# A change to a kernel

A Trainium2 kernel in raw Bass. Each change is traced through the code before it is run; then its result is given, and at the end why.

## The inputs

The reference program's inputs, by name, type and shape:

~~~text
L0_attn_x: float32 [32, 256, 128]
L0_attn_W_in: float32 [512, 128]
L0_attn_conv_w: float32 [256, 1, 4]
L0_attn_conv_b: float32 [256]
L0_attn_W_x: float32 [288, 256]
L0_attn_W_dt: float32 [256, 256]
L0_attn_b_dt: float32 [256]
L0_attn_A_log: float32 [256, 16]
L0_attn_D: float32 [256]
L0_attn_W_out: float32 [128, 256]
L0_ffn_w_gate: float32 [128, 8]
L0_ffn_w1: float32 [8, 128, 256]
L0_ffn_w3: float32 [8, 128, 256]
L0_ffn_w2: float32 [8, 256, 128]
~~~

## The kernel

This version passes the check below. Parts that the changes do not touch are left out, as marked.

~~~python
import concourse.bass as bass
from concourse import mybir
from contextlib import ExitStack
F32 = mybir.dt.float32
F32R = mybir.dt.float32r
I32 = mybir.dt.int32
U32 = mybir.dt.uint32
ALU = mybir.AluOpType
ACT = mybir.ActivationFunctionType
AX_X = mybir.AxisListType.X
P = 128
BATCH, SEQ, D = 32, 256, 128
TOKENS = BATCH * SEQ
TILES = TOKENS // P
GROUP = 512
GROUPS = TOKENS // GROUP
GT = GROUP // P
SPG = GROUP // SEQ
INNER, STATE, TAPS = 256, 16, 4
HALVES = INNER // P
EXPERTS, HID, TOP_K = 8, 256, 2
SLOTS = 512
PAIRS = TOKENS * TOP_K
MOE_TILES = (PAIRS + EXPERTS * (SLOTS - 1)) // SLOTS
EPS = 1e-5
QUARTERS = 4
FILLED = 16 * 2 * GT
QT = TILES // QUARTERS
OWN, SHARE, HOME = D, D + 2, D + 4
ROW = D + 5
STEPS_A = 11
EXP_CAP = 40.0
SLOT3 = 3
REGION = TOKENS + SLOTS
CHUNKS = ((0, 1), (1, 1), (2, 2))
SETUP_AT = (5, 7, 9)
ROWS_V = (0, 1, 2, 3, 14, 15)
ROWS_A = tuple(g for g in range(GROUPS) if g not in ROWS_V)
RANKS_AT = (3, 11, 15)
ROOTS_AT = {6: 2, 8: 3}
BLOCK = 2 * GT
BLOCKS = TILES // BLOCK
SUMS = (6, 7, 0, 1, 2, 3, 4, 5)
EARLY = (6, 7)
STORES = (0, 1, 2, 3, 4, 5, 6, 7)
OUTS = 4
CHAIN = 7
def block_kernel(nc, x, W_in, conv_w, conv_b, W_x, W_dt, b_dt, A_log, D_skip, W_out,
                 w_gate, w1, w3, w2, out):
    xs_dram = nc.dram_tensor("moe_in", (EXPERTS * REGION, ROW), F32, kind="Internal").ap()
    yt_dram = nc.dram_tensor("moe_out", (PAIRS, D), F32, kind="Internal").ap()
    ctx = ExitStack()
    with ctx:
        def sb(name, shape, dt=F32):
            return ctx.enter_context(nc.sbuf_tensor(name, shape, dt))
        def pb(name):
            return ctx.enter_context(nc.psum_tensor(name, [P, 2 * GROUP], F32))
        def sem(name):
            return ctx.enter_context(nc.semaphore(name))
        xacc = sb("xacc", [P, TILES, D])
        xnT = sb("xnT", [P, TOKENS])
        xn = sb("xn", [P, TILES * ROW])
        xn_row = xn[:, :].rearrange("p (t r) -> p t r", r=ROW)
        WinT = sb("WinT", [P, 2 * INNER])
        Wc = sb("Wc", [P, HALVES, INNER])
        WgB = sb("WgB", [P, 4, P])
        WoT = sb("WoT", [P, HALVES, D])
        cw = sb("cw", [P, HALVES, TAPS])
        cb = sb("cb", [P, HALVES])
        bdt = sb("bdt", [P, HALVES])
        dsk = sb("dsk", [P, HALVES])
        dsk8 = sb("dsk8", [P, HALVES])
        wg = sb("wg", [P, EXPERTS])
        ident = sb("ident", [P, P])
        slot_u = sb("slot_u", [P, TOP_K, TILES], U32)
        eid_i = sb("eid_i", [P, MOE_TILES], I32)
        src_i = sb("src_i", [P, MOE_TILES], I32)
        dst_u = sb("dst_u", [P, MOE_TILES, GT], U32)
        pad_i = sb("pad_i", [P, EXPERTS], I32)
        nbdt = sb("nbdt", [P, HALVES])
        bdt05 = sb("bdt05", [P, HALVES])
        chosen = sb("chosen", [P, TOP_K, TILES, EXPERTS])
        sf = sb("sf", [P, TOP_K, TILES])
        zrow = sb("zrow", [P, 1, ROW])
        tile_r = sb("tile_r", [P, MOE_TILES])
        mine = sb("mine", [P, GT, TOP_K])
        part = sb("part", [P, GT, TOP_K])
        slot_p = sb("slot_p", [P, 2, GT])
        acc = sb("acc", [P, HALVES, GROUP])
        xc = sb("xc", [P, SLOT3, HALVES, GROUP])
        sz = sb("sz", [P, SLOT3, HALVES, GROUP])
        ebuf = sb("ebuf", [P, HALVES, GROUP])
        th = sb("th", [P, HALVES, GROUP])
        al = sb("al", [P, HALVES, GROUP])
        gbuf = sb("gbuf", [P, HALVES, GROUP])
        hbuf = sb("hbuf", [P, HALVES, GROUP])
        ybuf = sb("ybuf", [P, HALVES, GROUP])
        y2 = sb("y2", [P, HALVES, GROUP])
        thg = sb("thg", [P, SLOT3, 2, GROUP])
        whi = sb("whi", [P, 2, 2 * HID], F32R)
        wlo = sb("wlo", [P, 2, 2 * HID], F32R)
        xhi = sb("xhi", [P, 2, SLOTS], F32R)
        xlo = sb("xlo", [P, 2, SLOTS], F32R)
        def in_xn(at, n):
            return xn[:, at:at + n]
        w13 = [in_xn(512 * b, 512) for b in range(2)]
        w2b = [in_xn(1024 + 256 * b, 256) for b in range(2)]
        xs = [in_xn(1536 + GT * ROW * b, GT * ROW).rearrange("p (j r) -> p j r", j=GT) for b in range(2)]
        sil = in_xn(2600, 1024)
        hid = [in_xn(3624 + 1024 * b, 1024) for b in range(2)]
        yo = [in_xn(5672 + 512 * b, 512).rearrange("p (j d) -> p j d", j=GT) for b in range(OUTS)]
        def flat(t):
            return t.rearrange("p a b -> p (a b)")
        win_raw = flat(acc[:, :, :])[:, 0:512].rearrange("p (a b) -> p a b", a=4)
        wdt_raw = flat(acc[:, :, :])[:, 512:1024].rearrange("p (a b) -> p a b", a=2)
        wx_raw = flat(ebuf[:, :, :])[:, 0:512].rearrange("p (a b) -> p a b", a=2)
        wxB = ebuf[0:STATE, 1, 0:256]
        wxC = ebuf[0:STATE, 1, 256:512]
        wo_raw = flat(th[:, :, :])[:, 0:256]
        wdtT = flat(th[:, :, :])[:, 512:1024].rearrange("p (a b) -> p a b", a=2)
        inv16 = th[0:STATE, 0, 256:256 + P]
        ones_pp = flat(al[:, :, :])[:, 0:128]
        tri = flat(al[:, :, :])[:, 128:256]
        iot = flat(al[:, :, :])[:, 256:640].bitcast(I32)
        ones64 = flat(al[:, :, :])[:, 640:704]
        thr = flat(al[:, :, :])[:, 704:832].rearrange("p (e m) -> p e m", e=EXPERTS)
        rev = flat(al[:, :, :])[:, 832:840]
        tix = flat(al[:, :, :])[:, 840:840 + MOE_TILES]
        nte = flat(al[:, :, :])[:, 896:904]
        nti = flat(al[:, :, :])[:, 904:912]
        reg0 = flat(al[:, :, :])[:, 912:920]
        eid_f = flat(al[:, :, :])[:, 920:920 + MOE_TILES]
        row_f = flat(al[:, :, :])[:, 960:960 + MOE_TILES]
        skip = flat(al[:, :, :])[:, 1000:1008]
        pad_f = flat(al[:, :, :])[:, 1008:1016]
        st = flat(gbuf[:, :, :])[:, 0:QT * 6].rearrange("p (j s) -> p j s", s=6)
        mv = flat(gbuf[:, :, :])[:, 128:256].rearrange("p (q j s) -> p q j s", q=QUARTERS, s=2)
        var = flat(gbuf[:, :, :])[:, 256:320].rearrange("p (q j) -> p q j", q=QUARTERS)
        rst = flat(gbuf[:, :, :])[:, 320:384].rearrange("p (q j) -> p q j", q=QUARTERS)
        lnv = flat(gbuf[:, :, :])[:, 384:448].rearrange("p (q j) -> p q j", q=QUARTERS)
        nrt = flat(gbuf[:, :, :])[:, 448:448 + QT]
        rstd = sb("rstd", [P, QUARTERS, QT])
        shift = sb("shift", [P, QUARTERS, QT])
        def je(t):
            return t.rearrange("p (j e) -> p j e", e=EXPERTS)
        L = je(hbuf[:, 0, :])
        L2 = je(hbuf[:, 1, :])
        oh1, oh2 = chosen[:, 0], chosen[:, 1]
        msk = je(y2[:, 0, :])
        tmp = je(y2[:, 1, :])
        tot = je(sz[:, 2, 0, :])
        inc = je(sz[:, 2, 1, :])
        m1 = gbuf[:, 1, 0:64]
        m2 = gbuf[:, 1, 64:128]
        c1 = gbuf[:, 1, 128:192]
        dlt = gbuf[:, 1, 320:384]
        den = gbuf[:, 1, 384:448]
        cmp_m = flat(xc[:, 2, :, :])[:, 0:EXPERTS * 16].rearrange("p (e m) -> p e m", e=EXPERTS)
        cmp_t = flat(xc[:, 2, :, :])[:, 128:128 + MOE_TILES * EXPERTS].rearrange("p (t e) -> p t e", e=EXPERTS)
        cmp_s = flat(xc[:, 2, :, :])[:, 512:512 + MOE_TILES * EXPERTS].rearrange("p (t e) -> p t e", e=EXPERTS)
        tail = flat(xc[:, 2, :, :])[:, 896:896 + MOE_TILES]
        PA, PB, PC, PD = pb("PA"), pb("PB"), pb("PC"), pb("PD")
        s_x = [sem(f"s_x_{q}") for q in range(QUARTERS)]
        s_x0 = sem("s_x0")
        s_wg = sem("s_wg")
        s_wld = sem("s_wld")
        s_zrow = sem("s_zrow")
        s_fill = sem("s_fill")
        s_cst = sem("s_cst")
        s_wtp = sem("s_wtp")
        s_wcp = sem("s_wcp")
        s_dve = sem("s_dve")
        s_var = sem("s_var")
        s_lnv = sem("s_lnv")
        s_std = sem("s_std")
        s_shift = sem("s_shift")
        s_xn = sem("s_xn")
        s_xna = sem("s_xna")
        s_xt = sem("s_xt")
        s_xnT = sem("s_xnT")
        s_lg = sem("s_lg")
        s_lcp = sem("s_lcp")
        s_msk = sem("s_msk")
        s_rk = sem("s_rk")
        s_dlt = sem("s_dlt")
        s_edl = sem("s_edl")
        s_slot = sem("s_slot")
        s_eid = sem("s_eid")
        s_tab = sem("s_tab")
        s_scat = sem("s_scat")
        s_xp = sem("s_xp")
        s_z = sem("s_z")
        s_tap0 = sem("s_tap0")
        s_taps = sem("s_taps")
        s_cv = sem("s_cv")
        s_xc = sem("s_xc")
        s_sz = sem("s_sz")
        s_u = sem("s_u")
        s_g = sem("s_g")
        s_abs = sem("s_abs")
        s_exp = sem("s_exp")
        s_ln = sem("s_ln")
        s_dt = sem("s_dt")
        s_th = sem("s_th")
        s_al = sem("s_al")
        s_thg = sem("s_thg")
        s_ch = sem("s_ch")
        s_y2 = sem("s_y2")
        s_out = sem("s_out")
        s_add = sem("s_add")
        s_w13 = [sem(f"s_w13_{b}") for b in range(2)]
        s_w2 = [sem(f"s_w2_{b}") for b in range(2)]
        s_xs = [sem(f"s_xs_{b}") for b in range(2)]
        s_ys = [sem(f"s_ys_{b}") for b in range(OUTS)]
        s_whi = sem("s_whi")
        s_wlo = sem("s_wlo")
        s_T = sem("s_T")
        s_xhi = sem("s_xhi")
        s_xlo = sem("s_xlo")
        s_h1 = sem("s_h1")
        s_h3 = sem("s_h3")
        s_sil = sem("s_sil")
        s_hid = sem("s_hid")
        s_y = sem("s_y")
        s_yc = sem("s_yc")
        s_mine = sem("s_mine")
        s_part = sem("s_part")
        s_ps = sem("s_ps")
        s_dst = sem("s_dst")
        s_got = [sem(f"s_got_{k}") for k in range(BLOCKS)]
        s_store = sem("s_store")
        x_q = x.rearrange("b l d -> (b l) d").rearrange("(q j p) d -> q p j d", q=QUARTERS, p=P)
        out_t = out.rearrange("b l d -> (b l) d").rearrange("(j p) d -> p j d", p=P)
        yt_b = yt_dram.rearrange("(b k p j) d -> p b k j d", k=TOP_K, p=P, j=BLOCK)
        ctx.enter_context(nc.allow_non_contiguous_dma(reason="three vectors of 256 elements"))
        block = ctx.enter_context(nc.Block())
        def mixer(eng, step, first, last):
            def whole(g):
                step(g, g % SLOT3, g + 1 < GROUPS, 0 <= g < GROUPS, 1 <= g <= GROUPS, g >= 2)
            start = max(first, 2)
            for g in range(first, min(start, last)):
                whole(g)
            turns = max(min(last, GROUPS - 1) - start, 0) // SLOT3
            if turns:
                with eng.Fori(0, turns) as i:
                    for k in range(SLOT3):
                        step(i * SLOT3 + (start + k), (start + k) % SLOT3, True, True, True, True)
            for g in range(start + turns * SLOT3, last):
                whole(g)
        def rows_v(quarters):
            return sum(g < quarters * QT // GT for g in ROWS_V)
        def rows_a(quarters):
            return sum(g < quarters * QT // GT for g in ROWS_A)
        @block.sync
        def _(sp):
# ... lines 256 to 264 left out
            sp.dma_start(wdt_raw, W_dt.rearrange("(a p) k -> p a k", p=P)).then_inc(s_wld, 16)
            sp.dma_start(wx_raw, W_x[2 * STATE:, :].rearrange("(a p) i -> p a i", p=P)).then_inc(s_wld, 16)
            sp.dma_start(wxB, W_x[0:STATE, :]).then_inc(s_wld, 16)
            sp.dma_start(wxC, W_x[STATE:2 * STATE, :]).then_inc(s_wld, 16)
            sp.dma_start(wo_raw, W_out).then_inc(s_wld, 16)
            sp.dma_start(cw[:, :, :], conv_w.rearrange("(c p) o k -> p c (o k)", p=P)).then_inc(s_wld, 16)
            sp.dma_start(cb[:, :], conv_b.rearrange("(c p) -> p c", p=P)).then_inc(s_wld, 16)
            sp.dma_start(bdt[:, :], b_dt.rearrange("(c p) -> p c", p=P)).then_inc(s_wld, 16)
            sp.dma_start(dsk[:, :], D_skip.rearrange("(c p) -> p c", p=P)).then_inc(s_wld, 16)
            def entry(table, t, last):
                at = slice(t, t + 1) if isinstance(t, int) else bass.ds(t, 1)
                return sp.value_load(table[0:1, at], min_val=0, max_val=last)
            def load_up(t, b, first):
                e = entry(eid_i, t, EXPERTS - 1)
                row = entry(src_i, t, EXPERTS * REGION - SLOTS)
                if not first:
                    sp.wait_ge(s_whi, t - 1)
                    sp.wait_ge(s_wlo, t - 1)
                dst = w13[b].rearrange("p (a h) -> p a h", a=2)
                sp.dma_start(dst[:, 0, :], w1[bass.ds(e, 1)].rearrange("e d h -> d (e h)")).then_inc(s_w13[b], 16)
                sp.dma_start(dst[:, 1, :], w3[bass.ds(e, 1)].rearrange("e d h -> d (e h)")).then_inc(s_w13[b], 16)
                if not first:
                    sp.wait_ge(s_T, t - 1)
                    sp.wait_ge(s_part, t - 1)
                    sp.wait_ge(s_dst, t - 1)
                sp.dma_start(xs[b],
                             xs_dram[bass.ds(row, SLOTS), :].rearrange("(j p) d -> p j d", p=P)).then_inc(s_xs[b], 16)
            def load_down(t, b, first):
                e = entry(eid_i, t, EXPERTS - 1)
                if not first:
                    sp.wait_ge(s_y, t - 1)
                sp.dma_start(w2b[b].rearrange("p (o k d) -> p o k d", o=1, k=HALVES),
                             w2[bass.ds(e, 1)].rearrange("e (k p) d -> p e k d", p=P)).then_inc(s_w2[b], 16)
            sp.wait_ge(s_eid, 1)
            sp.wait_ge(s_zrow, 1)
            for e in range(EXPERTS):
                row = entry(pad_i, e, EXPERTS * REGION - SLOTS)
                sp.dma_start(xs_dram[bass.ds(row, SLOTS), :].rearrange("(j p) d -> p j d", p=P),
                             zrow[:, :, :].broadcast_to([P, GT, ROW])).then_inc(s_fill, 16)
            sp.wait_ge(s_fill, 16 * EXPERTS)
            sp.wait_ge(s_scat, 16 * TOP_K * TILES)
            load_up(0, 0, True)
            load_down(0, 0, True)
            load_up(1, 1, True)
            load_down(1, 1, True)
            load_up(2, 0, False)
            load_up(3, 1, False)
            with sp.Fori(0, (MOE_TILES - 5) // 2) as i:
                load_down(i * 2 + 2, 0, False)
                load_up(i * 2 + 4, 0, False)
                load_down(i * 2 + 3, 1, False)
                load_up(i * 2 + 5, 1, False)
            t = MOE_TILES - 3
            load_down(t, 0, False)
            load_up(t + 2, 0, False)
            load_down(t + 1, 1, False)
            load_down(t + 2, 0, False)
            for k in STORES:
                sp.wait_ge(s_got[k], 16 * TOP_K)
                sp.wait_ge(s_add, 2 * k + 3)
                at = slice(k * BLOCK, (k + 1) * BLOCK)
                sp.dma_start(out_t[:, at], xacc[:, at]).then_inc(s_store, 16)
            sp.wait_ge(s_store, 16 * BLOCKS)
        @block.gpsimd
        def _(gp):
            gp.memset(ident[:, :], 0.0).then_inc(s_cst, 1)
            gp.memset(tri, 0.0).then_inc(s_cst, 1)
            gp.memset(ones_pp, 1.0).then_inc(s_cst, 1)
            gp.memset(inv16, 1.0 / STATE).then_inc(s_cst, 1)
            gp.memset(ones64, 1.0).then_inc(s_cst, 1)
            gp.iota(iot[:, 0:128], [[0, EXPERTS], [SLOTS, 16]], base=0, channel_multiplier=0).then_inc(s_cst, 1)
            gp.iota(iot[:, 128:128 + EXPERTS], [[-1, EXPERTS]], base=EXPERTS, channel_multiplier=0).then_inc(s_cst, 1)
            gp.iota(iot[:, 256:256 + MOE_TILES], [[1, MOE_TILES]], base=0, channel_multiplier=0).then_inc(s_cst, 1)
            gp.iota(iot[:, 320:320 + EXPERTS], [[REGION, EXPERTS]], base=0, channel_multiplier=0).then_inc(s_cst, 1)
            gp.iota(iot[:, 136:136 + TILES], [[TOP_K * P * BLOCK, BLOCKS], [1, BLOCK]], base=0, channel_multiplier=BLOCK).then_inc(s_cst, 1)
            gp.iota(iot[:, 200:201], [[0, 1]], base=PAIRS, channel_multiplier=1).then_inc(s_cst, 1)
            gp.wait_ge(s_cst, 11)
            gp.affine_select(out=ident[:, :], in_=ident[:, :], compare_op=ALU.not_equal, fill=1.0,
                             base=0, pattern=[[-1, P]], channel_multiplier=1).then_inc(s_cst, 1)
            gp.affine_select(out=tri, in_=tri, compare_op=ALU.is_ge, fill=1.0,
                             base=0, pattern=[[-1, P]], channel_multiplier=1).then_inc(s_cst, 1)
            for n, (q0, qn) in enumerate(CHUNKS):
                gp.wait_ge(s_slot, n + 1)
                gp.wait_ge(s_xn, rows_v(q0 + qn))
                if rows_a(q0 + qn):
                    gp.wait_ge(s_xna, rows_a(q0 + qn))
                for j in range(q0 * QT, (q0 + qn) * QT):
                    for k in range(TOP_K):
                        gp.indirect_dma_start(xs_dram, bass.IndirectOffsetOnAxis(ap=slot_u[:, k, j:j + 1], axis=0),
                                              xn_row[:, j, :], None).then_inc(s_scat, 16)
            for t in range(MOE_TILES):
                gp.wait_ge(s_dst, t + 1)
                gp.wait_ge(s_yc, t + 1)
                for j in range(GT):
                    gp.indirect_dma_start(yt_dram, bass.IndirectOffsetOnAxis(ap=dst_u[:, t, j:j + 1], axis=0),
                                          yo[t % OUTS][:, j, :], None, bounds_check=PAIRS - 1, oob_is_err=False).then_inc(s_ys[t % OUTS], 16)
            for b in range(OUTS):
                gp.wait_ge(s_ys[b], 16 * GT * len(range(b, MOE_TILES, OUTS)))
            for pair in range(0, BLOCKS, 2):
                for c in range(TOP_K):
                    for k in SUMS[pair:pair + 2]:
                        if c:
                            gp.wait_ge(s_got[k], 16)
                        elif k not in EARLY:
                            gp.wait_ge(s_add, 2 * k + 3)
                        gp.dma_start(xacc[:, k * BLOCK:(k + 1) * BLOCK, :], yt_b[:, k, c],
                                     accum_op=ALU.add).then_inc(s_got[k], 16)
        @block.tensor
        def _(pe):
            def setup(r):
                if r == 0:
                    pe.wait_ge(s_wld, 16 * 10)
                    for a in range(4):
                        pe.transpose(PB[:, a * P:(a + 1) * P], win_raw[:, a, :], ident[:, :])
                    for kb in range(2):
                        for ob in range(2):
                            at = 512 + kb * 256 + ob * 128
                            last = pe.transpose(PB[:, at:at + P], wdt_raw[:, ob, kb * P:(kb + 1) * P], ident[:, :])
                elif r == 1:
                    pe.wait_ge(s_wcp, 2)
                    for ib in range(2):
                        pe.transpose(PB[:, ib * P:(ib + 1) * P], wo_raw[:, ib * P:(ib + 1) * P], ident[:, :])
                    for n, rows in enumerate((wxB, wxC)):
                        for ib in range(2):
                            at = 512 + (n * 2 + ib) * P
                            last = pe.matmul(PB[:, at:at + P], rows[:, ib * P:(ib + 1) * P], inv16, start=True, stop=True)
                else:
                    pe.wait_ge(s_wcp, 4)
                    for ib in range(2):
                        for kb in range(2):
                            last = pe.matmul(PB[:, ib * 256:(ib + 1) * 256], wx_raw[:, kb, ib * P:(ib + 1) * P],
                                             wdtT[:, kb, :], start=(kb == 0), stop=(kb == 1))
                last.then_inc(s_wtp, 1)
            pe.wait_ge(s_cst, 13)
            pe.wait_ge(s_wg, 16)
            def logits(g):
                pe.wait_ge(s_xnT, g + 1)
                q = g * GT // QT
                if q >= 2:
                    pe.wait_ge(s_lcp, q - 1)
                for j in range(GT * g, GT * g + GT):
                    at = (q + 1) % 2 * 512 + j * EXPERTS
                    last = pe.matmul(PC[:, at:at + EXPERTS], xnT[:, j * P:(j + 1) * P],
                                     wg[:, :], start=True, stop=True)
                last.then_inc(s_lg, 1)
            def ranks(n):
                q0, qn = CHUNKS[n]
                pe.wait_ge(s_msk, n + 1)
                m = msk[:, q0 * QT:(q0 + qn) * QT, :].rearrange("p j e -> p (j e)")
                at, to = q0 * QT * EXPERTS, (q0 + qn) * QT * EXPERTS
                pe.matmul(PD[:, at:to], tri, m, start=True, stop=True).then_inc(s_rk, 1)
                pe.matmul(PD[:, 512 + at:512 + to], ones_pp, m, start=True, stop=True).then_inc(s_rk, 1)
            def mix(g, slot, a, b, c, d):
                static = isinstance(g, int)
                if a:
                    src = xnT[:, bass.ds(g * GROUP + GROUP, GROUP)] if not static else \
                        xnT[:, (g + 1) * GROUP:(g + 2) * GROUP]
                    if not (static and g + 1 < 1):
                        pe.wait_ge(s_taps, g + 1)
                    for c_ in range(HALVES):
                        last = pe.matmul(PA[:, c_ * GROUP:(c_ + 1) * GROUP], WinT[:, c_ * P:(c_ + 1) * P], src,
                                         start=True, stop=True)
                    last.then_inc(s_xp, 1)
# ... lines 428 to 438 left out
                if b:
# ... lines 440 to 444 left out
                    for c_ in range(HALVES):
                        for k in range(HALVES):
                            last = pe.matmul(PC[:, c_ * GROUP:(c_ + 1) * GROUP], Wc[:, k, c_ * P:(c_ + 1) * P],
                                             xc[:, slot, k, :], start=(k == 0), stop=(k == 1))
                    last.then_inc(s_u, 1)
                if a:
# ... lines 451 to 454 left out
                    for c_ in range(HALVES):
                        last = pe.matmul(PB[:, c_ * GROUP:(c_ + 1) * GROUP],
                                         WinT[:, INNER + c_ * P:INNER + (c_ + 1) * P], src, start=True, stop=True)
                    last.then_inc(s_z, 1)
                if b:
                    if not (static and g < 1):
                        pe.wait_ge(s_thg, g)
                    else:
                        pe.wait_ge(s_slot, len(CHUNKS))
                    for n in range(2):
                        for k in range(HALVES):
                            last = pe.matmul(PD[:, n * GROUP:(n + 1) * GROUP], WgB[:, n * 2 + k, :],
                                             xc[:, slot, k, :], start=(k == 0), stop=(k == 1))
                    last.then_inc(s_g, 1)
            for g in range(GROUPS):
# ... lines 470 to 475 left out
                for j in range(GT):
                    t = g * GT + j
                    at = (g % 2) * 512 + j * P
                    last = pe.transpose(PA[:, at:at + P], xn_row[:, t, 0:D], ident[:, :])
                last.then_inc(s_xt, 1)
                if g * GT % QT:
# ... lines 482 to 486 left out
                for n, (q0, qn) in enumerate(CHUNKS):
                    if g == RANKS_AT[n]:
                        if n == len(CHUNKS) - 1:
                            pe.wait_ge(s_xnT, GROUPS)
                            pe.wait_ge(s_wcp, 8)
# ... lines 492 to 495 left out
            def transp(t, n, b, first):
                pe.wait_ge(s_xs[b], n * 16 + 16)
                if not first:
                    pe.wait_ge(s_xhi, t)
                    pe.wait_ge(s_xlo, t)
                for j in range(GT):
                    last = pe.transpose(PD[:, j * P:(j + 1) * P], xs[b][:, j, 0:D], ident[:, :])
                last.then_inc(s_T, 1)
# ... lines 504 to 518 left out
            def down(t, n, b, first):
                pe.wait_ge(s_hid, t + 1)
                pe.wait_ge(s_w2[b], n * 16 + 16)
                if not first:
                    pe.wait_ge(s_yc, t)
                for j in range(GT):
                    for k in range(HALVES):
                        last = pe.matmul(PD[:, 512 + j * D:512 + (j + 1) * D],
                                         hid[b][:, k * SLOTS + j * P:k * SLOTS + (j + 1) * P],
                                         w2b[b][:, k * D:(k + 1) * D], start=(k == 0), stop=(k == 1))
                last.then_inc(s_y, 1)
# ... lines 530 to 538 left out
            down(0, 0, 0, True)
            with pe.Fori(0, (MOE_TILES - 3) // 2) as i:
                up(i * 2 + 2, 0, False)
                transp(i * 2 + 3, i + 1, 1, False)
# ... lines 543 to 545 left out
                down(i * 2 + 2, i + 1, 0, False)
            t = MOE_TILES - 1
            up(t, 0, False)
            down(t - 1, (t - 1) // 2, 1, False)
            down(t, t // 2, 0, False)
            pe.wait_ge(s_sil, MOE_TILES)
            pe.wait_ge(s_hid, MOE_TILES)
            pe.wait_ge(s_yc, MOE_TILES)
            mixer(pe, mix, STEPS_A, GROUPS + 2)
        @block.scalar
        def _(act):
            act.preload_act_table_set("natural_log_exp_and_others")
            def setup(r):
                act.wait_ge(s_wtp, r + 1)
                if r == 0:
                    act.activation(WinT[:, :], PB[:, 0:512], ACT.Copy).then_inc(s_wcp, 1)
                    act.activation(wdtT, PB[:, 512:1024].rearrange("p (a b) -> p a b", a=2), ACT.Copy).then_inc(s_wcp, 1)
                elif r == 1:
                    act.activation(WoT[:, :, :], PB[:, 0:256].rearrange("p (a b) -> p a b", a=2), ACT.Copy,
                                   scale=-0.125).then_inc(s_wcp, 1)
# ... lines 566 to 573 left out
            def softmax_exp(n):
                q0, qn = CHUNKS[n]
                J = slice(q0 * QT, (q0 + qn) * QT)
                if n == 2:
                    act.preload_act_table_set("natural_log_exp_and_others")
                act.wait_ge(s_dlt, n + 1)
                act.activation(den[:, J], dlt[:, J], ACT.Exp).then_inc(s_edl, 1)
            def normalise(g):
                q = g * GT // QT
                act.wait_ge(s_shift, q + 1)
                for t in range(g * GT, (g + 1) * GT):
                    at = slice(t - q * QT, t - q * QT + 1)
                    last = act.activation(xn_row[:, t, 0:D], xacc[:, t, :], ACT.Identity,
                                          bias=shift[:, q, at], scale=rstd[:, q, at])
                last.then_inc(s_xna, 1)
            def root(q):
                act.wait_ge(s_var, q + 1)
                act.activation(lnv[:, q], var[:, q], ACT.Ln).then_inc(s_lnv, 1)
                act.wait_ge(s_lnv, q + 1)
                act.activation(rst[:, q], lnv[:, q], ACT.Exp, scale=-0.5).then_inc(s_std, 1)
            def take(g):
                act.wait_ge(s_xt, g + 1)
                act.activation(xnT[:, g * GROUP:(g + 1) * GROUP], PA[:, (g % 2) * 512:(g % 2) * 512 + 512],
                               ACT.Copy).then_inc(s_xnT, 1)
                if g - 1 in SETUP_AT:
                    setup(SETUP_AT.index(g - 1))
# ... lines 600 to 614 left out
            def mix(g, slot, a, b, c, d):
# ... lines 616 to 619 left out
                if a:
# ... lines 621 to 623 left out
                    for c_ in range(HALVES):
                        last = act.activation(acc[:, c_, :], PA[:, c_ * GROUP:(c_ + 1) * GROUP], ACT.Identity,
                                              bias=cb[:, c_:c_ + 1], scale=cw[:, c_, TAPS - 1:TAPS])
                    last.then_inc(s_tap0, 1)
# ... lines 628 to 639 left out
                if b:
# ... lines 641 to 644 left out
                    for c_ in range(HALVES):
                        last = act.activation(ebuf[:, c_, :], PC[:, c_ * GROUP:(c_ + 1) * GROUP], ACT.Abs,
                                              bias=bdt[:, c_:c_ + 1])
                    last.then_inc(s_abs, 1)
# ... lines 649 to 668 left out
            def round_w(t, n, b, first):
                act.wait_ge(s_w13[b], n * 32 + 32)
                if not first:
                    act.wait_ge(s_h3, t - 1)
                act.activation(whi[:, b, :], w13[b], ACT.Copy).then_inc(s_whi, 1)
            def round_x(t, b):
                act.wait_ge(s_T, t + 1)
                act.activation(xhi[:, b, :], PD[:, 0:512], ACT.Copy).then_inc(s_xhi, 1)
            def gate(t, first):
                act.wait_ge(s_h1, t + 1)
                if not first:
                    act.wait_ge(s_hid, t)
                act.activation(sil, PA[:, :], ACT.Silu).then_inc(s_sil, 1)
            def tile_step(t, n, b, more):
                if more:
                    round_w(t + 1, n + b, 1 - b, False)
                gate(t, False)
                if more:
                    round_x(t + 1, 1 - b)
# ... lines 688 to 697 left out
            round_x(3, 1)
            with act.Fori(0, (MOE_TILES - 5) // 2) as i:
                tile_step(i * 2 + 3, i + 1, 1, True)
                tile_step(i * 2 + 4, i + 2, 0, True)
            t = MOE_TILES - 2
            tile_step(t, t // 2, 1, True)
            tile_step(t + 1, (t + 1) // 2, 0, False)
            mixer(act, mix, STEPS_A, GROUPS + 2)
        @block.vector
        def _(ve):
            count = [0]
            def link(ins):
                count[0] += 1
                ins.then_inc(s_dve, 1)
                ve.wait_ge(s_dve, count[0])
            ve.sem_inc(s_add, 1)
            def spread(q, j0, j1):
                if j0 == 0:
                    ve.wait_ge(s_x[q] if q else s_x0, 16)
                for j in range(j0, j1):
                    if q == 0 and j == QT // 2:
                        ve.wait_ge(s_x[q], 16)
                    last = ve.bn_stats(st[:, j, :], xacc[:, q * QT + j, :])
                link(last)
            def variance(q):
                for j in range(QT):
                    last = ve.bn_aggr(mv[:, q, j, :], st[:, j, :])
                link(last)
                ve.tensor_scalar(var[:, q], mv[:, q, :, 1], EPS, None, ALU.add).then_inc(s_var, 1)
                ve.wait_ge(s_var, q + 1)
            def factors(q):
                ve.wait_ge(s_std, q + 1)
                link(ve.tensor_tensor(nrt, var[:, q], rst[:, q], ALU.mult))
                link(ve.scalar_tensor_tensor(nrt, nrt, -0.5, rst[:, q], ALU.mult, ALU.mult))
                link(ve.scalar_tensor_tensor(rstd[:, q], nrt, 1.5, rst[:, q], ALU.add, ALU.mult))
                ve.scalar_tensor_tensor(shift[:, q], mv[:, q, :, 0], -1.0, rstd[:, q],
                                        ALU.mult, ALU.mult).then_inc(s_shift, 1)
            def scale(g):
                q = g * GT // QT
                ve.wait_ge(s_shift, q + 1)
                for t in range(g * GT, (g + 1) * GT):
                    at = slice(t - q * QT, t - q * QT + 1)
                    last = ve.tensor_scalar(xn_row[:, t, 0:D], xacc[:, t, :], rstd[:, q, at], shift[:, q, at],
                                            ALU.mult, ALU.add)
                last.then_inc(s_xn, 1)
            def pick(logit, best, oh, t_, c_, shape):
                rev_b = rev.unsqueeze(1).broadcast_to(shape)
                link(ve.reduce_max(best, logit, AX_X))
                link(ve.tensor_tensor(t_, logit, best.unsqueeze(2).broadcast_to(shape), ALU.is_equal))
                link(ve.tensor_tensor(t_, t_, rev_b, ALU.mult))
                link(ve.reduce_max(c_, t_, AX_X))
                link(ve.tensor_tensor(oh, rev_b, c_.unsqueeze(2).broadcast_to(shape), ALU.is_equal))
            def take_logits(q):
                ve.wait_ge(s_lg, (q + 1) * QT // GT)
                at, Q = (q + 1) % 2 * 512, slice(q * QT, (q + 1) * QT)
                ve.tensor_copy(L[:, Q, :], je(PC[:, at:at + 512])[:, Q, :]).then_inc(s_lcp, 1)
            def chunk(n):
                q0, qn = CHUNKS[n]
                return q0 * QT, qn * QT, slice(q0 * QT, (q0 + qn) * QT)
            def choose(n):
                j0, jn, J = chunk(n)
                shape = [P, jn, EXPERTS]
                ve.wait_ge(s_lcp, (j0 + jn) // QT)
                pick(L[:, J, :], m1[:, J], oh1[:, J, :], tmp[:, J, :], xn_row[:, J, OWN], shape)
                link(ve.scalar_tensor_tensor(L2[:, J, :], oh1[:, J, :], -3.0e38, L[:, J, :], ALU.mult, ALU.add))
                pick(L2[:, J, :], m2[:, J], oh2[:, J, :], tmp[:, J, :], xn_row[:, J, OWN + 1], shape)
                ve.tensor_tensor(msk[:, J, :], oh1[:, J, :], oh2[:, J, :], ALU.add).then_inc(s_msk, 1)
                ve.tensor_tensor(dlt[:, J], m2[:, J], m1[:, J], ALU.subtract).then_inc(s_dlt, 1)
            def place(n):
# ... lines 767 to 780 left out
                ve.wait_ge(s_edl, n + 1)
                link(ve.tensor_scalar(c1[:, J], den[:, J], 1.0, None, ALU.add))
                link(ve.reciprocal(xn_row[:, J, SHARE], c1[:, J]))
                link(ve.tensor_tensor(xn_row[:, J, SHARE + 1], xn_row[:, J, SHARE], den[:, J], ALU.mult))
                ve.tensor_copy(slot_u[:, :, J], sf[:, :, J]).then_inc(s_slot, 1)
            def chain(g, slot, part):
                prv = (slot + 2) % SLOT3
                gates = thg[:, prv]
                def step(ins):
                    ins.then_inc(s_ch, 1)
                def after(n):
                    ve.wait_ge(s_ch, g * CHAIN - CHAIN + n)
                if part == 0:
# ... lines 794 to 796 left out
                    step(ve.tensor_scalar(al[:, :, :], al[:, :, :], 0.01, 0.99, ALU.max, ALU.min))
                elif part == 1:
                    after(2)
                    step(ve.memset(al[:, :, :].rearrange("p a (s l) -> p a s l", s=SPG)[:, :, :, 0], 0.0))
                    ve.wait_ge(s_thg, g)
                    step(ve.scalar_tensor_tensor(gbuf[:, :, :], gates[:, 0:1, :].broadcast_to([P, HALVES, GROUP]), 1.0,
                                                 gbuf[:, :, :], ALU.add, ALU.mult))
                elif part == 2:
                    after(4)
                    step(ve.tensor_tensor_scan(hbuf[:, :, :].rearrange("p a b -> p (a b)"),
                                               al[:, :, :].rearrange("p a b -> p (a b)"),
                                               gbuf[:, :, :].rearrange("p a b -> p (a b)"), 0.0, ALU.mult, ALU.add))
                elif part == 3:
                    after(5)
                    step(ve.scalar_tensor_tensor(ybuf[:, :, :], gates[:, 1:2, :].broadcast_to([P, HALVES, GROUP]), 1.0,
                                                 hbuf[:, :, :], ALU.add, ALU.mult))
                else:
# ... lines 814 to 821 left out
            def softplus(g):
                ve.wait_ge(s_ln, g + 1)
                for c_ in range(HALVES):
                    last = ve.scalar_tensor_tensor(ebuf[:, c_, :], PC[:, c_ * GROUP:(c_ + 1) * GROUP],
                                                   nbdt[:, c_:c_ + 1], ebuf[:, c_, :], ALU.max, ALU.add)
                last.then_inc(s_dt, 1)
            def tap(g, j, c_):
                if c_ == 0:
                    if j == 1:
                        ve.wait_ge(s_tap0, g + 2)
                    else:
                        ve.wait_ge(s_cv, g * 2 + j + 1)
                a_v = acc[:, c_, :].rearrange("p (s l) -> p s l", s=SPG)[:, :, j:SEQ]
                p_v = PA[:, c_ * GROUP:(c_ + 1) * GROUP].rearrange("p (s l) -> p s l", s=SPG)
                ins = ve.scalar_tensor_tensor(a_v, p_v[:, :, 0:SEQ - j], cw[:, c_, TAPS - 1 - j:TAPS - j],
                                              a_v, ALU.mult, ALU.add)
                if c_ == HALVES - 1:
                    ins.then_inc(s_taps if j == TAPS - 1 else s_cv, 1)
            def add_out(g):
                static = isinstance(g, int)
                ve.wait_ge(s_out, g)
                if static and (g - 2) // 2 in EARLY:
                    ve.wait_ge(s_got[(g - 2) // 2], 16 * TOP_K)
                at = bass.ds(g * GT - 2 * GT, GT) if not static else slice((g - 2) * GT, (g - 1) * GT)
                ve.tensor_tensor(xacc[:, at, :], PB[:, 0:GROUP].rearrange("p (j d) -> p j d", j=GT),
                                 xacc[:, at, :], ALU.add).then_inc(s_add, 1)
            def mix(g, slot, a, b, c, d):
# ... lines 849 to 873 left out
            def mix_before_experts(g, slot, a, b, c, d):
                tap(g, 1, 0)
                tap(g, 1, 1)
                add_out(g)
                chain(g, slot, 0)
                for j in (2, 3):
                    tap(g, j, 0)
                    tap(g, j, 1)
                softplus(g)
            QG = QT // GT
# ... lines 884 to 890 left out
            ve.tensor_copy(rev, iot[:, 128:128 + EXPERTS])
            ve.tensor_copy(tix, iot[:, 256:256 + MOE_TILES])
            ve.tensor_copy(reg0, iot[:, 320:320 + EXPERTS])
            ve.tensor_copy(xn_row[:, :, HOME], iot[:, 136:136 + TILES])
            link(ve.memset(zrow[:, :, :], 0.0))
            ve.tensor_copy(zrow[:, 0, HOME:HOME + 1], iot[:, 200:201]).then_inc(s_zrow, 1)
# ... lines 897 to 920 left out
            place(2)
            cnt = inc[:, TILES - 1, :]
            link(ve.tensor_tensor(cmp_m, thr, cnt.unsqueeze(2).broadcast_to([P, EXPERTS, 16]), ALU.is_lt))
            link(ve.reduce_sum(nte, cmp_m, AX_X))
            link(ve.tensor_tensor_scan(nti, ones64[:, 0:EXPERTS], nte, 0.0, ALU.mult, ALU.add))
            te = [P, MOE_TILES, EXPERTS]
            link(ve.tensor_scalar(skip, nte, -float(SLOTS), float(REGION), ALU.mult, ALU.add))
            link(ve.tensor_tensor(cmp_t, nti.unsqueeze(1).broadcast_to(te), tix.unsqueeze(2).broadcast_to(te),
# ... lines 929 to 932 left out
            link(ve.scalar_tensor_tensor(row_f, tix, float(SLOTS), row_f, ALU.mult, ALU.add))
            link(ve.tensor_scalar(tail, row_f, float(EXPERTS * REGION), None, ALU.is_lt))
            link(ve.tensor_tensor(row_f, row_f, tail, ALU.mult))
            link(ve.tensor_scalar(tail, tail, -1.0, 1.0, ALU.mult, ALU.add))
            link(ve.scalar_tensor_tensor(row_f, tail, cnt[:, 0:1], row_f, ALU.mult, ALU.add))
            link(ve.tensor_copy(src_i[:, :], row_f))
            link(ve.tensor_scalar(eid_f, eid_f, float(EXPERTS - 1), None, ALU.min))
            link(ve.tensor_tensor(pad_f, cnt, reg0, ALU.add))
            link(ve.tensor_copy(pad_i[:, :], pad_f))
# ... lines 942 to 944 left out
            ve.wait_ge(s_tab, 1)
            ve.wait_ge(s_slot, len(CHUNKS))
            ve.wait_ge(s_eid, 1)
            mixer(ve, mix, 1, STEPS_A - 1)
            mixer(ve, mix_before_experts, STEPS_A - 1, STEPS_A)
            def low(t, b, first):
                ve.wait_ge(s_xhi, t + 1)
                if not first:
                    ve.wait_ge(s_h3, t - 1)
                ve.tensor_tensor(xlo[:, b, :], PD[:, 0:512], xhi[:, b, :].bitcast(F32), ALU.subtract).then_inc(s_xlo, 1)
            def glu(t, b, first):
                ve.wait_ge(s_h3, t + 1)
                ve.wait_ge(s_sil, t + 1)
                if not first:
                    ve.wait_ge(s_y, t - 1)
                ve.tensor_tensor(hid[b], sil, PB[:, :], ALU.mult).then_inc(s_hid, 1)
            def low_w(t, b, first):
                ve.wait_ge(s_whi, t + 1)
                if not first:
                    ve.wait_ge(s_h3, t - 1)
                ve.tensor_tensor(wlo[:, b, :], w13[b], whi[:, b, :].bitcast(F32), ALU.subtract).then_inc(s_wlo, 1)
            def tile_at(t):
                return slice(t, t + 1) if isinstance(t, int) else bass.ds(t, 1)
            def match(t, n, b, first):
                ve.wait_ge(s_xs[b], n * 16 + 16)
                if not first:
                    ve.wait_ge(s_part, t)
                    ve.wait_ge(s_dst, t)
                ve.tensor_tensor(mine[:, :, :], xs[b][:, :, OWN:OWN + TOP_K],
                                 tile_r[:, tile_at(t)].unsqueeze(2).broadcast_to([P, GT, TOP_K]),
                                 ALU.is_equal).then_inc(s_mine, 1)
            def share(t, b, first):
                ve.wait_ge(s_mine, t + 1)
                if not first:
                    ve.wait_ge(s_ps, t)
                ve.tensor_tensor(part[:, :, :], mine[:, :, :], xs[b][:, :, SHARE:SHARE + TOP_K],
                                 ALU.mult).then_inc(s_part, 1)
                ve.scalar_tensor_tensor(dst_u[:, tile_at(t), :], mine[:, :, 1].unsqueeze(1), float(P * BLOCK),
                                        xs[b][:, :, HOME].unsqueeze(1), ALU.mult, ALU.add).then_inc(s_dst, 1)
            def sum_p(t, b, first):
                ve.wait_ge(s_part, t + 1)
                if not first:
                    ve.wait_ge(s_yc, t - 1)
                ve.reduce_sum(slot_p[:, b, :], part[:, :, :], AX_X).then_inc(s_ps, 1)
            def scale_y(t, b, ring, used):
                ve.wait_ge(s_y, t + 1)
                ve.wait_ge(s_ps, t + 1)
                if used is not None:
                    ve.wait_ge(s_ys[ring], used * (16 * GT))
                ve.tensor_tensor(yo[ring], PD[:, 512:1024].rearrange("p (j d) -> p j d", j=GT),
                                 slot_p[:, b, :].unsqueeze(2).broadcast_to([P, GT, D]), ALU.mult).then_inc(s_yc, 1)
            def tile_step_v(t, n, b, ring, used, early=False, last=False):
                if not last:
                    low_w(t + 1, 1 - b, early and t == 0)
                glu(t, b, early)
                if not last:
                    match(t + 1, n + b, 1 - b, False)
                    low(t + 1, 1 - b, early and t == 0)
                    share(t + 1, 1 - b, False)
                if not (early and t == 0):
                    scale_y(t - 1, 1 - b, ring, used)
                if not last:
                    sum_p(t + 1, 1 - b, early and t == 0)
            def static_step_v(t):
                u = t - 1
                tile_step_v(t, t // 2, t % 2, u % OUTS, u // OUTS if u >= OUTS else None, t < 2, t == MOE_TILES - 1)
            match(0, 0, 0, True)
            share(0, 0, True)
            sum_p(0, 0, True)
            low_w(0, 0, True)
            held = STEPS_A - 1
            low(0, 0, True)
            chain(held, held % SLOT3, 1)
            for t in range(2):
                static_step_v(t)
                chain(held, held % SLOT3, 2 + t)
            static_step_v(2)
            chain(held, held % SLOT3, 4)
            opening = 2 * OUTS - 1
            turns = (MOE_TILES - 1 - opening) // OUTS
            for t in range(3, opening):
                static_step_v(t)
            with ve.Fori(0, turns) as i:
                for k in range(OUTS):
                    u = opening - 1 + k
                    tile_step_v(i * OUTS + (opening + k), i * (OUTS // 2) + (opening + k) // 2, (opening + k) % 2,
                                u % OUTS, i + u // OUTS)
            for t in range(opening + turns * OUTS, MOE_TILES):
                static_step_v(t)
            t = MOE_TILES - 1
            scale_y(t, t % 2, t % OUTS, t // OUTS)
            for g in range(STEPS_A, GROUPS + 2):
                mix(g, g % SLOT3, g + 1 < GROUPS, g < GROUPS, g <= GROUPS, True)
_INS = ['L0_attn_x', 'L0_attn_W_in', 'L0_attn_conv_w', 'L0_attn_conv_b', 'L0_attn_W_x', 'L0_attn_W_dt',
        'L0_attn_b_dt', 'L0_attn_A_log', 'L0_attn_D', 'L0_attn_W_out', 'L0_ffn_w_gate', 'L0_ffn_w1',
        'L0_ffn_w3', 'L0_ffn_w2']
_OUTS = [((BATCH, SEQ, D), 'float32')]
def kernel(**inputs):
# ... lines 1043 to 1048 left out
    for name in _INS:
        a = _np.ascontiguousarray(inputs[name])
        arrays[f"in_{name}_dram"] = a
        args.append(nc.dram_tensor(f"in_{name}_dram", a.shape, _mybir.dt.from_np(a.dtype), kind="ExternalInput").ap())
    for i, (shape, dtype) in enumerate(_OUTS):
        dt = _mybir.dt.from_np(_np.dtype(dtype))
        args.append(nc.dram_tensor(f"out_{i}_dram", shape, dt, kind="ExternalOutput").ap())
# ... lines 1056 to 1059 left out
~~~

## The check

Each version is built for the chip and then run in the instruction-level simulator with its race detector on. The run must end, and the outputs must be finite and agree with the reference within bounds. A version can fail by a data race, a semaphore race, a deadlock, NaN or inf, wrong values, a read of memory that it has not written, or a refusal by the build. The simulator fills memory that was never written with NaN and refuses most reads of bytes that still belong to an earlier tile.

## Change 1, to the kernel above

~~~diff
--- before.py
+++ after.py
@@ -43,8 +43,9 @@
 SUMS = (6, 7, 0, 1, 2, 3, 4, 5)
 EARLY = (6, 7)
 STORES = (0, 1, 2, 3, 4, 5, 6, 7)
-OUTS = 4
+OUTS = 8
 CHAIN = 7
+FLIGHT = 2
 def block_kernel(nc, x, W_in, conv_w, conv_b, W_x, W_dt, b_dt, A_log, D_skip, W_out,
                  w_gate, w1, w3, w2, out):
     xs_dram = nc.dram_tensor("moe_in", (EXPERTS * REGION, ROW), F32, kind="Internal").ap()
@@ -108,7 +109,7 @@
         xs = [in_xn(1536 + GT * ROW * b, GT * ROW).rearrange("p (j r) -> p j r", j=GT) for b in range(2)]
         sil = in_xn(2600, 1024)
         hid = [in_xn(3624 + 1024 * b, 1024) for b in range(2)]
-        yo = [in_xn(5672 + 512 * b, 512).rearrange("p (j d) -> p j d", j=GT) for b in range(OUTS)]
+        yo = [xnT[:, GROUP * b:GROUP * (b + 1)].rearrange("p (j d) -> p j d", j=GT) for b in range(OUTS)]
         def flat(t):
             return t.rearrange("p a b -> p (a b)")
         win_raw = flat(acc[:, :, :])[:, 0:512].rearrange("p (a b) -> p a b", a=4)
@@ -187,7 +188,7 @@
         s_slot = sem("s_slot")
         s_eid = sem("s_eid")
         s_tab = sem("s_tab")
-        s_scat = sem("s_scat")
+        s_scat = [sem(f"s_scat_{b}") for b in range(FLIGHT)]
         s_xp = sem("s_xp")
         s_z = sem("s_z")
         s_tap0 = sem("s_tap0")
@@ -211,7 +212,7 @@
         s_w13 = [sem(f"s_w13_{b}") for b in range(2)]
         s_w2 = [sem(f"s_w2_{b}") for b in range(2)]
         s_xs = [sem(f"s_xs_{b}") for b in range(2)]
-        s_ys = [sem(f"s_ys_{b}") for b in range(OUTS)]
+        s_ys = [[sem(f"s_ys_{b}_{f}") for f in range(FLIGHT)] for b in range(OUTS)]
         s_whi = sem("s_whi")
         s_wlo = sem("s_wlo")
         s_T = sem("s_T")
@@ -302,7 +303,8 @@
                 sp.dma_start(xs_dram[bass.ds(row, SLOTS), :].rearrange("(j p) d -> p j d", p=P),
                              zrow[:, :, :].broadcast_to([P, GT, ROW])).then_inc(s_fill, 16)
             sp.wait_ge(s_fill, 16 * EXPERTS)
-            sp.wait_ge(s_scat, 16 * TOP_K * TILES)
+            for b in range(FLIGHT):
+                sp.wait_ge(s_scat[b], 16 * TOP_K * TILES // FLIGHT)
             load_up(0, 0, True)
             load_down(0, 0, True)
             load_up(1, 1, True)
@@ -350,16 +352,25 @@
                     gp.wait_ge(s_xna, rows_a(q0 + qn))
                 for j in range(q0 * QT, (q0 + qn) * QT):
                     for k in range(TOP_K):
+                        sent = j * TOP_K + k
+                        if sent >= FLIGHT:
+                            gp.wait_ge(s_scat[sent % FLIGHT], 16 * (sent // FLIGHT))
                         gp.indirect_dma_start(xs_dram, bass.IndirectOffsetOnAxis(ap=slot_u[:, k, j:j + 1], axis=0),
-                                              xn_row[:, j, :], None).then_inc(s_scat, 16)
+                                              xn_row[:, j, :], None).then_inc(s_scat[sent % FLIGHT], 16)
             for t in range(MOE_TILES):
                 gp.wait_ge(s_dst, t + 1)
                 gp.wait_ge(s_yc, t + 1)
                 for j in range(GT):
+                    f = j % FLIGHT
+                    if j >= FLIGHT:
+                        gp.wait_ge(s_ys[t % OUTS][f], t // OUTS * (16 * GT // FLIGHT) + 16 * (j // FLIGHT))
+                    elif t:
+                        gp.wait_ge(s_ys[(t - 1) % OUTS][f], ((t - 1) // OUTS + 1) * (16 * GT // FLIGHT))
                     gp.indirect_dma_start(yt_dram, bass.IndirectOffsetOnAxis(ap=dst_u[:, t, j:j + 1], axis=0),
-                                          yo[t % OUTS][:, j, :], None, bounds_check=PAIRS - 1, oob_is_err=False).then_inc(s_ys[t % OUTS], 16)
+                                          yo[t % OUTS][:, j, :], None, bounds_check=PAIRS - 1, oob_is_err=False).then_inc(s_ys[t % OUTS][f], 16)
             for b in range(OUTS):
-                gp.wait_ge(s_ys[b], 16 * GT * len(range(b, MOE_TILES, OUTS)))
+                for f in range(FLIGHT):
+                    gp.wait_ge(s_ys[b][f], 16 * GT // FLIGHT * len(range(b, MOE_TILES, OUTS)))
             for pair in range(0, BLOCKS, 2):
                 for c in range(TOP_K):
                     for k in SUMS[pair:pair + 2]:
@@ -990,7 +1001,8 @@
                 ve.wait_ge(s_y, t + 1)
                 ve.wait_ge(s_ps, t + 1)
                 if used is not None:
-                    ve.wait_ge(s_ys[ring], used * (16 * GT))
+                    for f in range(FLIGHT):
+                        ve.wait_ge(s_ys[ring][f], used * (16 * GT // FLIGHT))
                 ve.tensor_tensor(yo[ring], PD[:, 512:1024].rearrange("p (j d) -> p j d", j=GT),
                                  slot_p[:, b, :].unsqueeze(2).broadcast_to([P, GT, D]), ALU.mult).then_inc(s_yc, 1)
             def tile_step_v(t, n, b, ring, used, early=False, last=False):
~~~

### Trace

1. The diff, in order.
   - Constants: `OUTS` goes 4 to 8, and `FLIGHT = 2` is new.
   - `yo`: eight slices of `xnT`, columns 512b to 512b+511 (0 to 4095), in place of four slices of `xn` from 5672.
   - `s_scat`: one semaphore becomes two.
   - `s_ys`: four semaphores become 8 x 2.
   - SP: one wait on `s_scat` becomes two.
   - GpSimd row scatter: a wait before each DMA from the third on, and the increment goes to `s_scat[sent % 2]`.
   - GpSimd expert scatter: waits on `s_ys[..][f]` before each DMA, and the increment goes to `s_ys[t % OUTS][f]`. The drain has 16 waits.
   - Vector `scale_y`: two waits in place of one.
   - Through `OUTS`: `opening`, `turns`, and the ring, `used` and `n` arguments in the `Fori`.

2. Constants by hand. `TOKENS` = 8192, `TILES` = 64, `GROUPS` = 16 and `GT` = 4. `MOE_TILES` = (16384 + 8*511)//512 = 20472//512 = 39. `xnT` is [P, 8192] fp32, so the eight slices fit inside it. No SBUF is added. The printed `sem` declarations come to 85 before and 98 after (+1 for `s_scat`, +12 for `s_ys`), against the 256 on the core, of which some are reserved.

3. Does `yo` overwrite columns of `xnT` that are still needed? The writer of `xnT` is `take`, groups 0 to 15. Its readers on TensorE are `logits` and the `a` part of `mix`, where step g reads group g+1, columns `(g + 1) * GROUP:(g + 2) * GROUP`. After the experts, PE runs `mixer(pe, mix, STEPS_A, GROUPS + 2)`. Step 11 reads group 12 (columns 6144 to 6655), and step 14 reads group 15, the last, since `a` needs g + 1 < 16. The `yo` slices end at column 4095, which is group 7. Nothing after the experts reads groups 0 to 7.

4. Are the early reads finished before the first write of `yo`? The first write is `scale_y(0, ...)`, called in `static_step_v(1)`. Group 7 is read by mix step 6. In its own program order Vector has run `mix_before_experts` for step 10, whose `tap(g, 1, 0)` does `ve.wait_ge(s_tap0, g + 2)`, that is 12. ScalarE's tap reads PA for group 11, which PE filled through `s_xp`. PE's step 10 therefore follows step 6 with its z matmuls on the same source. Also, `scale_y` waits `s_y >= 1`, posted by the last matmul of `down(0, ...)`. The TensorE page of the Trainium skill (TensorE: Matmul & The Clock Gate) says that matmuls complete in program order, so earlier moving-operand reads are done by then. The `logits` reads lie earlier still in PE's stream.

5. Is ScalarE's write of `xnT` ordered before Vector's overwrite? `take` posts `s_xnT`, and PE waits `s_xnT, g + 1` in `logits` and `s_xnT, GROUPS` before the last `ranks`. PE then reaches `down(0)` and `s_y`. Both the write-after-write and the write-after-read order close. Parts of `mix` and its calls are left out. The printed order, with steps below 11 before the experts, is all that is needed here.

6. Old home of `yo`: `xn` columns 5672 to 7719. Later users of `xn` are `w13`, `w2b`, `xs`, `sil` and `hid`, up to column 5671. They keep their places, so no reader loses its bytes.

7. Row scatter counts. `CHUNKS` gives j = 0 to 15, 16 to 31, 32 to 63, contiguous, and `sent` = 2j + k, so `sent % 2` = k and `sent // 2` = j.
   - sent 0 and 1: no wait.
   - sent 2: wait `s_scat[0] >= 16`, one DMA issued on it.
   - sent 33 (j = 16, k = 1): wait `s_scat[1] >= 256`, 16 DMAs issued.
   - sent 127: wait `s_scat[1] >= 1008`, 63 issued.
   
   Each wait asks for exactly the sum issued so far, so no partial count of a later DMA can meet it. That is the hazard that the DMA page (DMA: Bandwidth & Descriptors) describes for two DMAs in flight on one semaphore, and here only one is in flight on each.

8. SP waits `16 * TOP_K * TILES // FLIGHT` = 1024 on each of the two, and each gets 64 * 16 = 1024. Both together cover all 128 scatters. The loads into `xn` and from `xs_dram` still come after them. Could SP and GpSimd now wait on each other? The new GpSimd waits concern only its own issued DMAs, and the row scatter waits on nothing from SP. The page fills wait on `s_eid` and `s_zrow`, so no cycle arises.

9. Expert scatter counts, with `16 * GT // FLIGHT` = 32 per tile and f.
   - t = 0: j = 0, 1 no wait. j = 2: `s_ys[0][0] >= 0 + 16`. j = 3: `s_ys[0][1] >= 16`.
   - t = 1: j = 0 waits `s_ys[0][0] >= 32`, j = 1 waits `s_ys[0][1] >= 32`. Tile 0 gave exactly that.
   - t = 8: j = 0 waits `s_ys[7][0] >= 32`. j = 2 waits `s_ys[0][0] >= 32 + 16` = 48; tile 0 gave 32 and j = 0 gave 16.
   - t = 38: j = 0 waits `s_ys[5][0] >= (37//8 + 1) * 32` = 160, from tiles 5, 13, 21, 29, 37. j = 3 waits `s_ys[6][1] >= 128 + 16` = 144.
   
   All are reachable and exact. Out-of-bounds rows do not change the full count that the drain already relied on, and the descriptor arguments are untouched.

10. Drain: ring 6 holds tiles 6, 14, 22, 30, 38, so 5 * 32 = 160. Ring 7 holds 7, 15, 23, 31, so 128. Each matches the increments issued. The accumulating DMAs that read `yt_dram` come after it.

11. Reuse of a ring on Vector. Slices j = 0, 2 post f = 0 and j = 1, 3 post f = 1, and `scale_y` waits for both at `used * 32`. Static: t = 8 has u = 7, no wait, first use. t = 9 has u = 8, ring 0, used 1, wait 32 on both. Can a later increment fill it early? Tile u's scatter needs `s_yc >= u + 1`, which this `scale_y` itself posts, so none can.

12. The `Fori`. `opening` = 15 and `turns` = (39 - 1 - 15)//8 = 2, so the loop covers t = 15 to 30 and the tail covers 31 to 38. At k = 0: t = 15 + 8i, u = 14 + 8i, ring 6, used i + 1. Ring 6 before tile 14 held tile 6 only, so one use. At k = 2: u = 16 + 8i, ring 0, used i + 2, matching tiles 0 and 8. `n` = 4i + (15 + k)//2 equals t//2, and the parity of 15 + k is t's, since 8i is even. In the tail, t = 31 has u = 30, ring 6, used 3 (tiles 6, 14, 22). The final `scale_y(38)` has ring 6, used 4, wait 128 on each f. Right.

13. Could slower scatters close a cycle? GpSimd at tile t waits for its own DMAs, `s_dst` and `s_yc`. Vector's `scale_y(u)` waits for tile u - 8's DMAs, which need `s_yc` and `s_dst` of that earlier tile only. The chain always runs to lower tiles, so it ends.

14. Legality. `xnT[:, ...]` is fp32 SBUF, Vector writes it from one PSUM input as before, and the GpSimd DMA reads SBUF. The slices start at multiples of 2048 bytes in `xnT`, element aligned. The `yo[ring][:, j, :]` shape stays [P, 128].

15. Weighing. No fault was found. The riskiest new access is `scale_y` writing `yo` over `xnT` groups 0 to 7 while the mixer is only partly done. It closes on `ve.wait_ge(s_y, t + 1)` together with the resumed mixer starting at step 11, which reads from group 12 on. The remaining risk is a use of `OUTS` or `s_scat` in a line left out. The forecast is a pass.

Verdict before the run: it passes the check (chance of passing: 92 in 100).

### Result

The version passed the check. It also gave the right result on a Trainium2 chip.

## Why change 1 passed

A near version failed with a semaphore race:

~~~text
SemaphoreRace: Pool (I-609) waits for semaphore $130 s_scat >= 16, which can be met by Pool (I-603) (incremented it to 16) and also by Pool (I-606) (incremented it to 32): on hardware the wait may pass after either.
~~~

From that version to this one:

~~~diff
--- before.py
+++ after.py
@@ -189,5 +189,5 @@
         s_eid = sem("s_eid")
         s_tab = sem("s_tab")
-        s_scat = sem("s_scat")
+        s_scat = [sem(f"s_scat_{b}") for b in range(FLIGHT)]
         s_xp = sem("s_xp")
         s_z = sem("s_z")
@@ -213,5 +213,5 @@
         s_w2 = [sem(f"s_w2_{b}") for b in range(2)]
         s_xs = [sem(f"s_xs_{b}") for b in range(2)]
-        s_ys = [sem(f"s_ys_{b}") for b in range(OUTS)]
+        s_ys = [[sem(f"s_ys_{b}_{f}") for f in range(FLIGHT)] for b in range(OUTS)]
         s_whi = sem("s_whi")
         s_wlo = sem("s_wlo")
@@ -304,5 +304,6 @@
                              zrow[:, :, :].broadcast_to([P, GT, ROW])).then_inc(s_fill, 16)
             sp.wait_ge(s_fill, 16 * EXPERTS)
-            sp.wait_ge(s_scat, 16 * TOP_K * TILES)
+            for b in range(FLIGHT):
+                sp.wait_ge(s_scat[b], 16 * TOP_K * TILES // FLIGHT)
             load_up(0, 0, True)
             load_down(0, 0, True)
@@ -354,19 +355,21 @@
                         sent = j * TOP_K + k
                         if sent >= FLIGHT:
-                            gp.wait_ge(s_scat, 16 * (sent - FLIGHT + 1))
+                            gp.wait_ge(s_scat[sent % FLIGHT], 16 * (sent // FLIGHT))
                         gp.indirect_dma_start(xs_dram, bass.IndirectOffsetOnAxis(ap=slot_u[:, k, j:j + 1], axis=0),
-                                              xn_row[:, j, :], None).then_inc(s_scat, 16)
+                                              xn_row[:, j, :], None).then_inc(s_scat[sent % FLIGHT], 16)
             for t in range(MOE_TILES):
                 gp.wait_ge(s_dst, t + 1)
                 gp.wait_ge(s_yc, t + 1)
                 for j in range(GT):
-                    sent = t * GT + j - FLIGHT
-                    if sent >= 0:
-                        u = sent // GT
-                        gp.wait_ge(s_ys[u % OUTS], (u // OUTS) * (16 * GT) + 16 * (sent % GT + 1))
+                    f = j % FLIGHT
+                    if j >= FLIGHT:
+                        gp.wait_ge(s_ys[t % OUTS][f], t // OUTS * (16 * GT // FLIGHT) + 16 * (j // FLIGHT))
+                    elif t:
+                        gp.wait_ge(s_ys[(t - 1) % OUTS][f], ((t - 1) // OUTS + 1) * (16 * GT // FLIGHT))
                     gp.indirect_dma_start(yt_dram, bass.IndirectOffsetOnAxis(ap=dst_u[:, t, j:j + 1], axis=0),
-                                          yo[t % OUTS][:, j, :], None, bounds_check=PAIRS - 1, oob_is_err=False).then_inc(s_ys[t % OUTS], 16)
+                                          yo[t % OUTS][:, j, :], None, bounds_check=PAIRS - 1, oob_is_err=False).then_inc(s_ys[t % OUTS][f], 16)
             for b in range(OUTS):
-                gp.wait_ge(s_ys[b], 16 * GT * len(range(b, MOE_TILES, OUTS)))
+                for f in range(FLIGHT):
+                    gp.wait_ge(s_ys[b][f], 16 * GT // FLIGHT * len(range(b, MOE_TILES, OUTS)))
             for pair in range(0, BLOCKS, 2):
                 for c in range(TOP_K):
@@ -999,5 +1002,6 @@
                 ve.wait_ge(s_ps, t + 1)
                 if used is not None:
-                    ve.wait_ge(s_ys[ring], used * (16 * GT))
+                    for f in range(FLIGHT):
+                        ve.wait_ge(s_ys[ring][f], used * (16 * GT // FLIGHT))
                 ve.tensor_tensor(yo[ring], PD[:, 512:1024].rearrange("p (j d) -> p j d", j=GT),
                                  slot_p[:, b, :].unsqueeze(2).broadcast_to([P, GT, D]), ALU.mult).then_inc(s_yc, 1)
~~~

The change limits GpSimd to two indirect DMAs in flight, with a wait for the older one before the next is issued. That is where it could most easily break.

In the near version both posted to a single `s_scat`. At `sent` = 2 the wait was `16 * (sent - FLIGHT + 1)` = 16 while 32 had been issued. The message names exactly this: I-603 or I-606 may satisfy `s_scat >= 16`. The DMA page of the Trainium skill (DMA: Bandwidth & Descriptors) agrees. DMAs can finish out of order, partial increments of a later one can fill the count, and a wait for the older of two such DMAs in flight needs one semaphore per in-flight slot.

Here `s_scat[sent % FLIGHT]` with `16 * (sent // FLIGHT)` asks for everything issued so far on that semaphore, so only one DMA is open on it. The expert scatter does the same with `s_ys[..][f]`: its near form had the same shape of wait but was not the one reported. The kernel before the change waited only for full sums: `16 * TOP_K * TILES` on SP, `16 * GT * len(range(b, MOE_TILES, OUTS))` on GpSimd, and `used * (16 * GT)` on Vector.

The second risk is `yo` on `xnT`, columns 0 to 4095. `ve.wait_ge(s_y, t + 1)` puts the first write behind PE's earlier reads, and the mixer resumes at step 11 with group 12, column 6144.

The trace in hindsight. The forecast was right. Step 7 decided it: each wait equals the sum issued on its semaphore, so a later DMA cannot stand in for an earlier one. Step 9 did the same for `s_ys`. A recount gives 16, 256 and 1008 for the row scatter, 160 and 144 at t = 38, and 85 then 98 declared semaphores. Step 1 is inexact in saying that the expert scatter waits on `s_ys` before each DMA: the first two DMAs of tile 0 have no such wait, as step 9 says. Steps 4 and 5 leaned on lines left out of `mix` and on unprinted calls before the experts; the pass settles these for the simulator, and the chip gave the right result as well. Step 15's doubt about unprinted uses of `OUTS` or `s_scat` is settled by the same pass. Step 15 ranked `yo` over `xnT` as riskiest, while the near version shows the split semaphores mattered as well.

To carry over. When a change limits how many DMAs are in flight, check that each wait asks for every increment issued so far on its semaphore, or that those it leaves out are ordered after the ones it counts; a wait for the older of two DMAs whose increments are not ordered needs one semaphore per in-flight slot.
